# Opening credit on the result-ring semaphores of the expert loop, given by scatters that write no rows

A Trainium2 kernel in raw Bass, reviewed for correctness before it was run.

## The reference

~~~python
import numpy as np
import jax
import jax.numpy as jnp
def _softmax(x, axis=-1):
    return jax.nn.softmax(x, axis=axis)
def _gelu(x):
    return jax.nn.gelu(x, approximate=True)
def _silu(x):
    return jax.nn.silu(x)
def _sigmoid(x):
    return jax.nn.sigmoid(x)
def _layernorm(x, axis=-1, eps=1e-05):
    m = jnp.mean(x, axis=axis, keepdims=True)
    v = jnp.var(x, axis=axis, keepdims=True)
    return (x - m) / jnp.sqrt(v + eps)
def _scatter_add(tgt, idx, src, axis=0):
    return tgt.at[idx].add(src)
def _segment_sum(src, seg, n):
    return jax.ops.segment_sum(src, seg, n)
kernel_name = 'mk_audio_tower_d1_tok_aud1d512_r4_cd9c0c'
def setup_inputs(seed: int=0):
    np.random.seed(seed)
    _w = jnp.asarray
    def _rec_inputs():
        import jax
        import jax.numpy as jnp
        _rk = jax.random.key(seed)
        x = -0.000928989 + 1.00043 * jax.random.normal(jax.random.fold_in(_rk, 1), (4, 20000), jnp.float32)
        return x
    x = _rec_inputs()
    def _L0_tok_setup():
        import jax, jax.numpy as jnp
        import numpy as np
        SEG_LEN = 48
        STRIDE = SEG_LEN // 2
        CURVATURE = 1.0
        BALL_EPS = 0.004
        MIN_NORM = 1e-15
        key = jax.random.key(seed)
        k1, k2, k3 = jax.random.split(key, 3)
        B, L, D = (128, 2048, 128)
        x_raw = jax.random.normal(k1, (B, L), dtype=jnp.float32)
        W = jax.random.normal(k2, (SEG_LEN, D), dtype=jnp.float32) * (1.0 / np.sqrt(SEG_LEN))
        b = jax.random.normal(k3, (D,), dtype=jnp.float32) * 0.01
        effective_scale = jnp.ones((1,), dtype=jnp.float32)
        return {'x_raw': x_raw, 'W': W, 'b': b, 'effective_scale': effective_scale}
    _L0_tok_all = _L0_tok_setup()
    _L0_tok_in = {k: v for k, v in _L0_tok_all.items() if k in ('W', 'b', 'effective_scale')}
    del _L0_tok_all
    def _L0_attn_setup():
        import jax, jax.numpy as jnp
        import numpy as np
        SIZE = 128
        B, S = (8, 512)
        def _fourier_filter(xf, real, imag):
            w = real.astype(xf.dtype) + 1j * imag.astype(xf.dtype)
            return jnp.fft.ifft(xf * w[None, None, :], axis=-1).real
        key = jax.random.key(seed)
        kx, = jax.random.split(key, 1)
        x = jax.random.normal(kx, (B, S, SIZE), dtype=jnp.float32)
        return {'x': x, 'q_real': jnp.ones((SIZE,), jnp.float32), 'q_imag': jnp.zeros((SIZE,), jnp.float32), 'k_real': jnp.ones((SIZE,), jnp.float32), 'k_imag': jnp.zeros((SIZE,), jnp.float32), 'v_real': jnp.ones((SIZE,), jnp.float32), 'v_imag': jnp.zeros((SIZE,), jnp.float32)}
    _L0_attn_all = _L0_attn_setup()
    _L0_attn_in = {k: v for k, v in _L0_attn_all.items() if k in ('q_real', 'q_imag', 'k_real', 'k_imag', 'v_real', 'v_imag')}
    del _L0_attn_all
    def _L0_ffn_setup():
        import jax, jax.numpy as jnp
        import numpy as np
        TOP_K = 2
        key = jax.random.key(seed)
        ks = jax.random.split(key, 6)
        B, T, C, E, H = (4, 1024, 128, 8, 512)
        x = jax.random.normal(ks[0], (B, T, C), dtype=jnp.float32)
        W_router = jax.random.normal(ks[1], (C, E), dtype=jnp.float32) * 0.02
        W1 = jax.random.normal(ks[2], (E, C, H), dtype=jnp.float32) * 0.02
        b1 = jnp.zeros((E, H), dtype=jnp.float32)
        W2 = jax.random.normal(ks[3], (E, H, C), dtype=jnp.float32) * 0.02
        b2 = jnp.zeros((E, C), dtype=jnp.float32)
        return {'x': x, 'W_router': W_router, 'W1': W1, 'b1': b1, 'W2': W2, 'b2': b2}
    _L0_ffn_all = _L0_ffn_setup()
    _L0_ffn_in = {k: v for k, v in _L0_ffn_all.items() if k in ('W_router', 'W1', 'b1', 'W2', 'b2')}
    del _L0_ffn_all
    return {'x': x, 'L0_tok_W': _L0_tok_in['W'], 'L0_tok_b': _L0_tok_in['b'], 'L0_tok_effective_scale': _L0_tok_in['effective_scale'], 'L0_attn_q_real': _L0_attn_in['q_real'], 'L0_attn_q_imag': _L0_attn_in['q_imag'], 'L0_attn_k_real': _L0_attn_in['k_real'], 'L0_attn_k_imag': _L0_attn_in['k_imag'], 'L0_attn_v_real': _L0_attn_in['v_real'], 'L0_attn_v_imag': _L0_attn_in['v_imag'], 'L0_ffn_W_router': _L0_ffn_in['W_router'], 'L0_ffn_W1': _L0_ffn_in['W1'], 'L0_ffn_b1': _L0_ffn_in['b1'], 'L0_ffn_W2': _L0_ffn_in['W2'], 'L0_ffn_b2': _L0_ffn_in['b2']}
def reference(x, L0_tok_W, L0_tok_b, L0_tok_effective_scale, L0_attn_q_real, L0_attn_q_imag, L0_attn_k_real, L0_attn_k_imag, L0_attn_v_real, L0_attn_v_imag, L0_ffn_W_router, L0_ffn_W1, L0_ffn_b1, L0_ffn_W2, L0_ffn_b2):
    import jax
    import jax.numpy as jnp
    def _L0_tok_ref(x_raw, W, b, effective_scale):
        import jax, jax.numpy as jnp
        import numpy as np
        SEG_LEN = 48
        STRIDE = SEG_LEN // 2
        CURVATURE = 1.0
        BALL_EPS = 0.004
        MIN_NORM = 1e-15
        B, L = x_raw.shape
        seg_len, D = W.shape
        N = (L - seg_len) // STRIDE + 1
        idx = jnp.arange(N)[:, None] * STRIDE + jnp.arange(seg_len)[None, :]
        segs = x_raw[:, idx]
        z = jnp.einsum('bnl,ld->bnd', segs, W) + b
        scale = jnp.tanh(effective_scale[0])
        u = z * scale
        sqrt_c = jnp.sqrt(jnp.float32(CURVATURE))
        u_norm = jnp.maximum(jnp.linalg.norm(u, axis=-1, keepdims=True), MIN_NORM)
        y = jnp.tanh(sqrt_c * u_norm) * u / (sqrt_c * u_norm)
        y_norm = jnp.maximum(jnp.linalg.norm(y, axis=-1, keepdims=True), MIN_NORM)
        maxnorm = (1.0 - BALL_EPS) / sqrt_c
        y = jnp.where(y_norm > maxnorm, y / y_norm * maxnorm, y)
        return y
    def _L0_attn_ref(x, q_real, q_imag, k_real, k_imag, v_real, v_imag):
        import jax, jax.numpy as jnp
        import numpy as np
        SIZE = 128
        B, S = (8, 512)
        def _fourier_filter(xf, real, imag):
            w = real.astype(xf.dtype) + 1j * imag.astype(xf.dtype)
            return jnp.fft.ifft(xf * w[None, None, :], axis=-1).real
        xf = jnp.fft.fft(x, axis=-1)
        q = _fourier_filter(xf, q_real, q_imag).astype(x.dtype)
        k = _fourier_filter(xf, k_real, k_imag).astype(x.dtype)
        v = _fourier_filter(xf, v_real, v_imag).astype(x.dtype)
        scale = np.sqrt(SIZE).astype(np.float32)
        attn = jnp.einsum('bsd,btd->bst', q, k) / scale
        attn = jax.nn.softmax(attn, axis=-1)
        return jnp.einsum('bst,btd->bsd', attn, v)
    def _L0_ffn_ref(x, W_router, W1, b1, W2, b2):
        import jax, jax.numpy as jnp
        import numpy as np
        TOP_K = 2
        B, T, C = x.shape
        E = W_router.shape[1]
        x_flat = x.reshape(B * T, C)
        logits = x_flat @ W_router
        probs = jax.nn.softmax(logits, axis=-1)
        topk_p, topk_i = jax.lax.top_k(probs, TOP_K)
        topk_p = topk_p / topk_p.sum(axis=-1, keepdims=True)
        combine = (jax.nn.one_hot(topk_i, E, dtype=x_flat.dtype) * topk_p[..., None]).sum(axis=1)
        out = jnp.zeros_like(x_flat)
        for e in range(E):
            h = jax.nn.relu(x_flat @ W1[e] + b1[e])
            y = h @ W2[e] + b2[e]
            out = out + combine[:, e:e + 1] * y
        return out.reshape(B, T, C)
    h = _L0_tok_ref(x, L0_tok_W, L0_tok_b, L0_tok_effective_scale)
    h = h + _L0_attn_ref(_layernorm(h, axis=-1), L0_attn_q_real, L0_attn_q_imag, L0_attn_k_real, L0_attn_k_imag, L0_attn_v_real, L0_attn_v_imag)
    h = h + _L0_ffn_ref(_layernorm(h, axis=-1), L0_ffn_W_router, L0_ffn_W1, L0_ffn_b1, L0_ffn_W2, L0_ffn_b2)
    return h
_drawn_inputs = setup_inputs
def setup_inputs(seed=0):
    import zlib
    import numpy as np
    out = dict(_drawn_inputs(seed))
    spreads = {'L0_attn_q_real': (1.0, 0.6),
     'L0_attn_q_imag': (0.0, 2.0),
     'L0_attn_k_real': (1.0, 0.6),
     'L0_attn_k_imag': (0.0, 2.0),
     'L0_attn_v_real': (1.0, 0.2),
     'L0_attn_v_imag': (0.0, 0.1),
     'L0_ffn_b1': (0.0, 0.42),
     'L0_ffn_b2': (0.0, 0.1)}
    factors = {'L0_tok_b': 4.586}
    for name, (base, spread) in spreads.items():
        noise = np.random.default_rng([zlib.crc32(name.encode()), seed]).standard_normal(out[name].shape)
        drawn = base * np.exp(spread * noise) if base else spread * noise
        out[name] = jnp.asarray(drawn.astype(out[name].dtype))
    for name, factor in factors.items():
        out[name] = (out[name] * factor).astype(out[name].dtype)
    return out
~~~

## The kernel before

This version passed the check below.

Parts that the change does not touch are left out, as marked.

~~~python
from contextlib import ExitStack
import numpy as np
import concourse.bass as bass
from concourse import mybir
F32 = mybir.dt.float32
F16 = mybir.dt.float16
BF16 = mybir.dt.bfloat16
I32 = mybir.dt.int32
U32 = mybir.dt.uint32
ALU = mybir.AluOpType
ACT = mybir.ActivationFunctionType
AX = mybir.AxisListType.X
P = 128
B, L = 4, 20000
SEG, STRIDE = 48, 24
N = (L - SEG) // STRIDE + 1
T = -(-N // P)
LAST = N - (T - 1) * P
NP = T * P
KH = N // 2
NT = B * T
E, H = 8, 512
HC = H // P
K = SEG + 1
EPS_LN = 1e-5
MIN_NORM = 1e-15
MAX_NORM = 1.0 - 0.004
S = 2 * P
R = B * N + S
DUMMY = E * R
ROW = P + 2
NS = (2 * B * N + E * (S - 1)) // S
RING = 4
NOWHERE = 16384.0
WC = 512
NCH = 2 * E
GROUPS = [(c * T + a, c * T + z) for c in range(B) for a, z in ((0, 4), (4, T))]
NGR = len(GROUPS)
W_MAX0, W_SCALE, W_SPLIT0 = 0, 11, 12
def build(nc, x, wb, scale1, tables, filters, wr, w1, b1t, w2, b2, out):
    ctx = ExitStack()
    with ctx:
        def sb(name, shape, dt=F32):
            return ctx.enter_context(nc.sbuf_tensor(name, shape, dt))
        def sem(name):
            return ctx.enter_context(nc.semaphore(name))
        ps = ctx.enter_context(nc.psum_tensor("ps", [P, 8, 512], F32))
# ... lines 48 to 83 left out
        bst = sb("bst", [P, T, 6])
        f, frs = sb("f", [P, NT]), sb("frs", [P, NT])
        tmp = sb("tmp", [P, 5, NT])
        half_c, mhalf_c = sb("half_c", [P, T]), sb("mhalf_c", [P, T])
        th = sb("th", [P, 2])
        xn = sb("xn", [P, T, P])
        xTh, xTl = sb("xTh", [P, B * NP], F16), sb("xTl", [P, B * NP], F16)
        yTh, yTl = sb("yTh", [P, B * NP], F16), sb("yTl", [P, B * NP], F16)
        v32 = sb("v32", [P, NT, P])
        prob = sb("prob", [P, 2, NP])
        probT = sb("probT", [P, 2, NP])
        nmax, nbias, rsum, rinv = (sb(n, [P, 2]) for n in ("nmax", "nbias", "rsum", "rinv"))
        st6 = sb("st6", [P, 2, 6])
        h2mv = sb("h2mv", [P, NT, 2])
        veps, rstd = sb("veps", [P, NT]), sb("rstd", [P, NT])
        x2f = sb("x2f", [P, 2, P])
        rowA, rowB = sb("rowA", [P, NT, ROW]), sb("rowB", [P, NT, ROW])
        rows = (rowA, rowB)
        def halves(row):
            return row[:, :, 0:P].bitcast(F16)
        x2T = sb("x2T", [P, 2, 2 * P], F16)
        lg, top8 = sb("lg", [P, NT, E]), sb("top8", [P, NT, E])
        ix8 = sb("ix8", [P, NT, E], U32)
        ixf = sb("ixf", [P, NT, 2])
        gate = sb("gate", [P, 3, NT])
        GN = max(z - a for a, z in GROUPS)
        m12 = sb("m12", [P, 2, NT, E])
        mh = sb("mh", [P, NT, E], BF16)
        hist = sb("hist", [P, NGR, E])
        seen = sb("seen", [P, NGR + 1, E], BF16)
        posb = sb("posb", [P, GN, E])
        q12 = sb("q12", [P, 2, GN, E])
        slotf = sb("slotf", [P, 2, GN])
        slot = sb("slot", [P, 2, NT], I32)
        iota8, ebase = sb("iota8", [P, E]), sb("ebase", [P, E])
        stepno = sb("stepno", [P, NS])
        cntf, ntl, cum, one8 = (sb(n, [P, E]) for n in ("cntf", "ntl", "cum", "one8"))
        cnti, ntli = sb("cnti", [P, E], I32), sb("ntli", [P, E], I32)
        past, pastn = sb("past", [P, NS, E]), sb("pastn", [P, NS, E])
        ej, sj = sb("ej", [P, NS]), sb("sj", [P, NS])
        onehot = sb("onehot", [P, NS, E])
        nbp, nbs = sb("nbp", [P, NS, HC, E]), sb("nbs", [P, NS + 2, HC])
        tab_e = sb("tab_e", [P, NS + 3], I32)
        tab_row = sb("tab_row", [P, NS], I32)
        tab_pad = sb("tab_pad", [P, E], I32)
        pad_row = sb("pad_row", [P, 2, ROW])
        xin = sb("xin", [P, RING, 2, ROW])
        ixy = sb("ixy", [P, RING, 2], I32)
        wy = sb("wy", [P, RING, 2])
        xeT = sb("xeT", [P, 2, 2 * S], F16)
        yb = sb("yb", [P, RING, 2, P])
        hu = v32[:].rearrange("p t d -> p (t d)")[:, 0:2 * HC * S].rearrange("p (u c) -> p u c", u=2)
        huh = xTh[:, 0:2 * HC * S].rearrange("p (u c) -> p u c", u=2)
        hul = xTl[:, 0:2 * HC * S].rearrange("p (u c) -> p u c", u=2)
        yin = [prob[:].rearrange("p a c -> p (a c)").rearrange("p (t k d) -> p t k d", t=T, k=2),
               probT[:].rearrange("p a c -> p (a c)").rearrange("p (t k d) -> p t k d", t=T, k=2)]
        xbuf = nc.dram_tensor("xbuf", [DUMMY + S, ROW], F32, kind="Internal").ap()
        ybuf = nc.dram_tensor("ybuf", [2 * B * N, P], F32, kind="Internal").ap()
        (ld_tab, ld_wb, ld_filt, ld_small, ld_w1, ld_w2, st_out) = map(sem, (
            "ld_tab", "ld_wb", "ld_filt", "ld_small", "ld_w1", "ld_w2", "st_out"))
        ld_seg = [sem(f"ld_seg{b}") for b in range(B)]
        (filt_ready, filt_mm, filt_cp, mx_ready, mx_red, splits_ready, ident_ready, c_mm, c_row, pool_c,
         ones_seg, pad_const, w_scaled, wh_ready, wl_ready) = map(sem, (
             "filt_ready", "filt_mm", "filt_cp", "mx_ready", "mx_red", "splits_ready", "ident_ready",
             "c_mm", "c_row", "pool_c", "ones_seg", "pad_const", "w_scaled", "wh_ready", "wl_ready"))
# ... lines 149 to 168 left out
        yin_ready = [sem(f"yin_ready{b}") for b in range(B)]
        yb_free = [sem(f"yb_free{r}") for r in range(RING)]
        C_G, C_V, C_R, C_1, C_2, C_B = range(6)
        TAIL = 6
# ... lines 173 to 176 left out
        NSTEP = NT + TAIL + 2
        block = ctx.enter_context(nc.Block())
        @block.sync
        def _(sp):
            sp.dma_start(tab[:], tables).then_inc(ld_tab, 16)
            sp.dma_start(filt[:], filters).then_inc(ld_filt, 16)
            for b in range(B):
                sp.dma_start(seg[:, b, 0:T - 1, 0:SEG],
                             bass.AP(tensor=x.tensor, offset=b * L,
                                     ap=[[STRIDE, P], [STRIDE * P, T - 1], [1, SEG]])).then_inc(ld_seg[b], 16)
                if b == 0:
                    sp.wait_ge(ones_seg, 1)
                sp.dma_start(seg[0:LAST, b, T - 1, 0:SEG],
                             bass.AP(tensor=x.tensor, offset=b * L + STRIDE * P * (T - 1),
                                     ap=[[STRIDE, LAST], [1, SEG]])).then_inc(ld_seg[b], 16)
                if b == 0:
                    sp.dma_start(wb_sb[:], wb).then_inc(ld_wb, 16)
# ... lines 194 to 198 left out
            def store_pad(row0):
                sp.dma_start(xbuf[row0, :].rearrange("(p j) d -> p j d", j=2), pad_row[:])\
                    .then_inc(pads_stored, 16)
            sp.wait_ge(pad_const, 1)
# ... lines 203 to 206 left out
                if g == NGR // 2:
                    sp.wait_ge(c_row, 1)
                    for k in range(3):
                        sp.dma_start(c3[k:k + 1, :], c3row[:, k, :]).then_inc(c3_ready, 16)
            sp.wait_ge(table_ready, 1)
            for e in range(E):
                row = sp.value_load(tab_pad[0:1, e:e + 1], min_val=0, max_val=DUMMY - S)
                store_pad(bass.ds(row, S))
            def load_rows(i, u, row0):
                n = RING * i + u
                sp.wait_ge(xe_mm, n + 1)
                sp.wait_ge(ix_ready, n + 1)
                sp.wait_ge(wy_ready, n + 1)
                sp.dma_start(xin[:, u % RING, :, :],
                             xbuf[row0, :].rearrange("(p j) d -> p j d", j=2)).then_inc(xin_ready[u % RING], 16)
            def row_of(n):
                return bass.ds(sp.value_load(tab_row[0:1, n], min_val=0, max_val=DUMMY), S)
            sp.wait_ge(pads_stored, 16 * (E + 1))
            sp.wait_ge(dispatched, 16 * 2 * NT)
            load_rows(0, 0, row_of(slice(0, 1)))
            with sp.Fori(0, (NS - 1) // RING) as i:
                for u in range(1, RING + 1):
                    load_rows(i, u, row_of(bass.ds(RING * i + u, 1)))
            for n in range(NS, NS + 2):
                load_rows(0, n, slice(DUMMY, DUMMY + S))
            def load_results(b):
                src = ybuf[2 * N * b:2 * N * (b + 1), :].rearrange("(n k) d -> n (k d)", k=2)
                dst = yin[b % 2].rearrange("p i k d -> p i (k d)")
                sp.dma_start(dst[:, 0:T - 1, :], src[0:N - LAST, :].rearrange("(i p) d -> p i d", p=P))\
                    .then_inc(yin_ready[b], 16)
                sp.dma_start(dst[0:LAST, T - 1, :], src[N - LAST:N, :]).then_inc(yin_ready[b], 16)
            for r in range(RING):
                sp.wait_ge(yb_free[r], 32 * len(range(r, NS, RING)))
            load_results(0)
            load_results(1)
            for b in range(B):
                sp.wait_ge(out_ready, b + 1)
                if b + 2 < B:
                    load_results(b + 2)
                sp.dma_start(out[b, 0:N - LAST, :].rearrange("(i p) d -> p i d", p=P),
                             h[:, b * T:b * T + T - 1, :]).then_inc(st_out, 16)
                sp.dma_start(out[b, N - LAST:N, :], h[0:LAST, b * T + T - 1, :]).then_inc(st_out, 16)
            sp.wait_ge(st_out, 32 * B)
        @block.gpsimd
        def _(pool):
            pool.memset(seg[:, :, T - 1, :], 0.0)
            pool.memset(mx_part[:], 0.0)
            pool.drain()
            pool.memset(seg[:, :, :, SEG:K], 1.0).then_inc(ones_seg, 1)
            pool.memset(half_c[:], 0.5)
            pool.memset(mhalf_c[:], -0.5).then_inc(pool_c, 1)
            pool.wait_ge(mx_ready, 1)
            pool.partition_all_reduce(mx_all[:, C_G:C_1], mx_part[:, C_G:C_1], P,
                                      bass.bass_isa.ReduceOp.max).then_inc(mx_red, 1)
            def norm(b):
                c = slice(b * T, (b + 1) * T)
                pool.wait_ge(sq_in, b + 1)
                pool.tensor_tensor(tmp[:, 1, c], tmp[:, 0, c], half_c[:], ALU.pow).then_inc(sq_ready, 1)
            def inverse(b):
                c = slice(b * T, (b + 1) * T)
                pool.wait_ge(var1_ready, b + 1)
                pool.tensor_tensor(tmp[:, 4, c], tmp[:, 3, c], mhalf_c[:], ALU.pow).then_inc(inv1_ready, 1)
            def embed(b):
                c = slice(b * T, (b + 1) * T)
                pool.wait_ge(xn_ready, b + 1)
                pool.tensor_tensor(h[:, c, :], h[:, c, :], f[:, c].unsqueeze(2).broadcast_to([P, T, P]),
                                   ALU.mult).then_inc(h_ready, 1)
            norm(0)
            norm(1)
            inverse(0)
            norm(2)
            inverse(1)
            norm(3)
            inverse(2)
            inverse(3)
            for b in range(B):
                embed(b)
            pool.memset(prob[:, :, N:NP], 0.0)
            pool.memset(ones[:], 1.0)
            pool.memset(one8[:], 1.0)
            pool.memset(c3[:], 0.0)
            pool.memset(mh[:], 0.0)
            pool.memset(seen[:], 0.0)
            pool.memset(pad_row[:], 0.0)
            pool.memset(slot[:], 2 * DUMMY)
            pool.memset(tab_e[:], 0)
            pool.memset(nbs[:, NS:NS + 2, :], 0.0)
            exact = dict(allow_small_or_imprecise_dtypes=True)
            pool.iota(iota8[:], pattern=[[1, E]], base=0, channel_multiplier=0, **exact)
            pool.iota(ebase[:], pattern=[[R, E]], base=0, channel_multiplier=0, **exact)
            pool.iota(stepno[:], pattern=[[1, NS]], base=0, channel_multiplier=0, **exact)
            for b in range(B):
                for k in range(2):
                    pool.iota(rows[k][:, b * T:b * T + T, ROW - 1], pattern=[[2 * P, T]], base=2 * N * b + k,
                              channel_multiplier=2, **exact)
            pool.drain().then_inc(pool_c, 1)
            pool.memset(pad_row[:, :, ROW - 1], NOWHERE)
            pool.drain().then_inc(pad_const, 1)
            for free in (xe_mm, ix_ready, wy_ready):
                pool.sem_inc(free, RING)
            todo = [(g, t, k) for g, (a, z) in enumerate(GROUPS) for t in range(a, z) for k in range(2)]
            def dispatch():
                g, t, k = todo.pop(0)
                if (t, k) == (GROUPS[g][0], 0):
                    pool.wait_ge(slot_ready, g + 1)
                    pool.wait_ge(dup_ready[g], 16)
                pool.indirect_dma_start(
                    xbuf, bass.IndirectOffsetOnAxis(ap=slot[:, k, t:t + 1], axis=0), rows[k][:, t, :], None,
                    bounds_check=DUMMY - 1, oob_is_err=False).then_inc(dispatched, 16)
            for t in range(NT):
                pool.wait_ge(var_ready, t + 1)
                pool.tensor_scalar(veps[:, t:t + 1], h2mv[:, t, 1:2], EPS_LN, 1.0, ALU.add, ALU.mult)
                pool.drain()
                pool.tensor_tensor(rstd[:, t:t + 1], veps[:, t:t + 1], mhalf_c[:, 0:1], ALU.pow)\
                    .then_inc(rstd_ready, 1)
                if t == W_MAX0 + 8:
                    pool.wait_ge(mx_ready, 2)
                    pool.partition_all_reduce(mx_all[:, C_1:], mx_part[:, C_1:], P,
                                              bass.bass_isa.ReduceOp.max).then_inc(mx_red, 1)
                for _ in range(2):
                    if GROUPS[todo[0][0]][1] + TAIL + 1 <= t:
                        dispatch()
            while todo:
                dispatch()
            def give_back(i, u):
                n = RING * i + u
                for j in range(2):
                    pool.wait_ge(y_ready, 2 * n + j + 1)
                    pool.sem_inc(y_seen, 1)
                    pool.indirect_dma_start(
                        ybuf, bass.IndirectOffsetOnAxis(ap=ixy[:, u % RING, j:j + 1], axis=0),
                        yb[:, u % RING, j, :], None,
                        bounds_check=2 * B * N - 1, oob_is_err=False).then_inc(yb_free[u % RING], 16)
            give_back(0, 0)
            with pool.Fori(0, (NS - 1) // RING) as i:
                for u in range(1, RING + 1):
                    give_back(i, u)
        @block.scalar
        def _(act):
            def seg_copy(b):
                act.wait_ge(segT_mm, b + 1)
                if b >= 2:
                    act.wait_ge(z_mm, b - 1)
                nc.scalar.copy(segT[:, b % 2, :], banks(4 * (b % 2), NP)[0:K, :]).then_inc(segT_ready, 1)
            def z_copy(b):
                act.wait_ge(z_mm, b + 1)
                nc.scalar.copy(h[:, b * T:b * T + T, :].rearrange("p t d -> p (t d)"),
                               banks(2, NP)).then_inc(z_ready, 1)
            def tanh_norm(b):
                act.wait_ge(clamp_ready, b + 1)
                nc.scalar.activation(tmp[:, 2, b * T:b * T + T], tmp[:, 1, b * T:b * T + T], ACT.Tanh)\
                    .then_inc(tanh_ready, 1)
            def project(b):
                cols = slice(b * NP, (b + 1) * NP)
                act.wait_ge(xT_mm, b + 1)
                nc.scalar.copy(xTh[:, cols], banks(4, NP)).then_inc(xTh_ready, 1)
                if b + 1 < B:
                    tanh_norm(b + 1)
                act.wait_ge(y_mm, b + 1)
                nc.scalar.copy(yTh[:, cols].rearrange("p (k c) -> p k c", k=2),
                               ps[:, 6:8, 0:NP // 2]).then_inc(yh_ready, 1)
                act.wait_ge(v_mm, b + 1)
                nc.scalar.activation(v32[:, b * T:b * T + T, :].rearrange("p t d -> p (t d)"), banks(0, NP),
                                     ACT.Copy, scale=inv2[:, C_V:C_V + 1]).then_inc(v_ready, 1)
            act.wait_ge(ld_wb, 32)
            nc.scalar.activation(th[:, 0:1], sc_in[:], ACT.Tanh).then_inc(scale_ready, 1)
            seg_copy(0)
# ... lines 374 to 380 left out
            z_copy(3)
            act.wait_ge(splits_ready, 1)
            for b in range(B):
                project(b)
            def softmax_exp(t):
                u = t % 2
                act.wait_ge(nb_ready, t + 1)
                if t >= 2:
                    act.wait_ge(pT_mm, t - 1)
                    act.wait_ge(o_used, t - 1)
                nc.scalar.activation(prob[:, u, 0:N].rearrange("p (k c) -> p k c", k=2),
                                     ps[:, 2 * u:2 * u + 2, 0:KH], ACT.Exp, bias=nbias[:, u:u + 1],
                                     scale=inv_s[:], accum_out=rsum[:, u:u + 1]).then_inc(p_ready, 1)
            softmax_exp(0)
            for t in range(NSTEP):
                m = t - 4
                if 0 <= m < NT:
                    act.wait_ge(x2_ready, m + 1)
                    nc.scalar.copy(halves(rowA)[:, m, 0:P], x2f[:, m % 2, :]).then_inc(x2h_ready, 1)
                m = t - 5
                if 0 <= m < NT:
                    act.wait_ge(x2T_mm, m + 1)
                    nc.scalar.copy(x2T[:, m % 2, :], ps[:, 7, 0:P].bitcast(F16)).then_inc(x2T_ready, 1)
                if t < NT:
                    act.wait_ge(pT_mm, t + 1)
                    if t >= 2:
                        act.wait_ge(o_mm, t - 1)
                    nc.scalar.copy(probT[:, t % 2, :], banks(4, NP)).then_inc(pT_ready, 1)
                if t + 1 < NT:
                    softmax_exp(t + 1)
                if 0 <= m < NT:
                    act.wait_ge(lg_mm, m + 1)
                    nc.scalar.copy(lg[:, m, :], ps[:, 5, NP - 512:NP - 512 + E]).then_inc(lg_ready, 1)
                for g in route_steps(t)[0]:
                    a, z = GROUPS[g]
                    act.wait_ge(d_ready, g + 1)
                    nc.scalar.activation(gate[:, 1, a:z], gate[:, 0, a:z], ACT.Exp,
                                         scale=inv2[:, C_R:C_R + 1]).then_inc(e_ready, 1)
                k = t - W_SPLIT0
                if 0 <= k < NCH:
                    if k == 0:
                        act.wait_ge(w_scaled, 1)
                        act.wait_ge(c_mm, 1)
                    if k >= 2:
                        act.wait_ge(wl_ready, k - 1)
                    c = C_1 if k < E else C_2
                    nc.scalar.activation(w_hi[k], raw[k], ACT.Copy, scale=sc2[:, c:c + 1]).then_inc(wh_ready, 1)
            def take_rows(i, u):
                n = RING * i + u
                act.wait_ge(xe_mm, n + 1 + RING)
                nc.scalar.copy(xeT[:, u % 2, :], ps[:, 4 + u % 2, 0:S].bitcast(F16)).then_inc(xe_ready, 1)
            def high(i, u):
                n = RING * i + u
                for q in range(2):
                    act.wait_ge(hu_ready, 2 * n + q + 1)
                    nc.scalar.copy(huh[:, u % 2, q * 2 * S:(q + 1) * 2 * S],
                                   hu[:, u % 2, q * 2 * S:(q + 1) * 2 * S]).then_inc(huh_ready, 1)
            def weigh(i, u):
                n = RING * i + u
                act.wait_ge(e_mm, n + 1)
                act.wait_ge(wy_ready, n + 1 + RING)
                act.wait_ge(yb_free[u % RING], 32 * (i + u // RING))
                for j in range(2):
                    nc.scalar.activation(yb[:, u % RING, j, :], ps[:, 6 + u % 2, j * P:(j + 1) * P], ACT.Copy,
                                         scale=wy[:, u % RING, j:j + 1]).then_inc(y_ready, 1)
            take_rows(0, 0)
            take_rows(0, 1)
            high(0, 0)
            act.wait_ge(h_mm, 2)
            take_rows(0, 2)
            high(0, 1)
            weigh(0, 0)
            with act.Fori(0, (NS - 1) // RING) as i:
                for u in range(1, RING + 1):
                    take_rows(i, u + 2)
                    high(i, u + 1)
                    weigh(i, u)
        @block.vector
        def _(dve):
            own = nc.vector
            dve.wait_ge(ld_tab, 16)
            dve.wait_ge(ld_filt, 16)
            own.tensor_scalar(filt[:], filt[:], 1.0 / P, None, ALU.mult)
            dve.drain()
            own.tensor_scalar(fneg[:], filt[:, 1:6:2], -1.0, None, ALU.mult)
            for q in range(3):
                own.tensor_scalar(fa[:, q, :], cos_t, filt[:, 2 * q:2 * q + 1], None, ALU.mult)
                own.tensor_scalar(fb[:, q, :], sin_t, filt[:, 2 * q:2 * q + 1], None, ALU.mult)
            dve.drain()
            for q in range(3):
                own.scalar_tensor_tensor(fa[:, q, :], sin_t, fneg[:, q:q + 1], fa[:, q, :], ALU.mult, ALU.add)
                own.scalar_tensor_tensor(fb[:, q, :], cos_t, filt[:, 2 * q + 1:2 * q + 2], fb[:, q, :],
                                         ALU.mult, ALU.add)
            dve.drain().then_inc(filt_ready, 1)
# ... lines 475 to 488 left out
            def make_scales(c):
                own.tensor_scalar(mx_all[:, c], mx_all[:, c], 2.0 ** -40, None, ALU.max)
                dve.drain()
                bits = mx_all[:, c].bitcast(I32)
                own.tensor_scalar(bits, bits, 0x7F800000, None, ALU.bitwise_and)
                dve.drain()
                own.tensor_scalar(sc2[:, c].bitcast(I32), bits, -1.0, float((254 + 14) << 23), ALU.mult, ALU.add)
                dve.drain()
                own.reciprocal(inv2[:, c], sc2[:, c])
                dve.drain()
            def split(hi, lo, full, c):
                own.tensor_scalar(hi[:], full[:], sc2[:, c:c + 1], None, ALU.mult)
                dve.drain()
                own.scalar_tensor_tensor(lo[:], full[:], sc2[:, c:c + 1], hi[:], ALU.mult, ALU.subtract)
# ... lines 503 to 520 left out
            def ball(b):
# ... lines 522 to 525 left out
                dve.drain()
                own.tensor_scalar(t1, t1, MIN_NORM, None, ALU.max)
                dve.drain().then_inc(clamp_ready, 1)
                own.reciprocal(t3, t1)
# ... lines 530 to 534 left out
                dve.drain()
                own.tensor_scalar(fb_, fb_, MIN_NORM, None, ALU.max)
                dve.drain()
                own.reciprocal(fb_, fb_)
# ... lines 539 to 546 left out
                dve.drain()
                own.tensor_scalar(t3, t3, EPS_LN, None, ALU.add)
                dve.drain().then_inc(var1_ready, 1)
            def first_norm(b):
# ... lines 551 to 570 left out
            dve.wait_ge(mx_red, 1)
            own.tensor_scalar(mx_all[:, 0:C_1], mx_all[:, 0:C_1], float(P), None, ALU.mult)
            dve.drain()
            make_scales(slice(C_G, C_1))
            own.tensor_scalar(inv_s[:], inv2[:, C_G:C_G + 1], float(1.0 / np.sqrt(P).astype(np.float32)), None,
                              ALU.mult)
            split(gh, gl, g32, C_G)
# ... lines 578 to 602 left out
            def row_bias(t):
                u = t % 2
                own.tensor_scalar(nbias[:, u:u + 1], nmax[:, u:u + 1], inv_s[:], -1.0, ALU.mult, ALU.mult)\
                   .then_inc(nb_ready, 1)
            def bc(ap, n):
                return ap.unsqueeze(2).broadcast_to([P, n, E])
            def tiles_of(a, z):
                if z % T:
# ... lines 611 to 616 left out
            for t in range(NSTEP):
# ... lines 618 to 638 left out
                for g in second:
# ... lines 640 to 645 left out
                    dve.wait_ge(e_ready, g + 1)
                    own.tensor_scalar(gate[:, 2, a:z], gate[:, 1, a:z], 1.0, None, ALU.add)
                done = dve.drain()
                if first:
# ... lines 650 to 713 left out
                if t == W_SCALE:
                    dve.wait_ge(mx_red, 2)
                    own.tensor_scalar(mx_all[:, C_1:C_1 + 1], mx_all[:, C_1:C_1 + 1], float(P), None, ALU.mult)
                    dve.drain()
                    own.tensor_tensor(mx_all[:, C_1:C_1 + 1], mx_all[:, C_1:C_1 + 1], mx_all[:, C_B:C_B + 1],
# ... lines 719 to 731 left out
                if t == W_SCALE + 1:
                    own.tensor_scalar(crow[:], crow[:], sc12[0:1, :], None, ALU.mult)
                if t in (W_SCALE + 2, W_SCALE + 4, W_SCALE + 6):
                    part = (t - W_SCALE - 2) // 2
# ... lines 736 to 742 left out
            cnt = ps[:, 6, 0:E]
            own.tensor_scalar(cnti[:], cnt, float(S - 1), None, ALU.add)
            own.tensor_tensor(tab_pad[:], cnt, ebase[:], ALU.add)
            dve.drain()
            own.tensor_scalar(ntli[:], cnti[:], S.bit_length() - 1, None, ALU.logical_shift_right)
            dve.drain()
            own.tensor_copy(ntl[:], ntli[:])
            dve.drain()
            own.tensor_tensor_scan(cum[:], one8[:], ntl[:], 0.0, ALU.mult, ALU.add)
            dve.drain()
            n_e = [P, NS, E]
            own.tensor_tensor(past[:], cum[:].unsqueeze(1).broadcast_to(n_e), stepno[:].unsqueeze(2).broadcast_to(n_e),
                              ALU.is_le)
# ... lines 756 to 759 left out
            own.reduce_sum(sj[:], pastn[:], AX)
            own.tensor_scalar(tab_e[:, 0:NS], ej[:], float(E - 1), None, ALU.min)
            dve.drain()
            own.tensor_tensor(sj[:], stepno[:], sj[:], ALU.subtract)
            own.tensor_scalar(ej[:], ej[:], float(R), None, ALU.mult)
            dve.drain()
            own.scalar_tensor_tensor(sj[:], sj[:], float(S), ej[:], ALU.mult, ALU.add)
            dve.drain()
            own.tensor_scalar(tab_row[:], sj[:], float(DUMMY), None, ALU.min)
            dve.drain().then_inc(table_ready, 1)
            own.tensor_copy(ej[:], tab_e[:, 0:NS])
            dve.drain()
            own.tensor_tensor(onehot[:], iota8[:].unsqueeze(1).broadcast_to(n_e), ej[:].unsqueeze(2).broadcast_to(n_e),
                              ALU.is_equal)
            dve.drain()
            for c in range(HC):
                own.tensor_tensor(nbp[:, :, c, :], onehot[:],
                                  nb1[:].rearrange("p (e c) -> p c e", c=HC)[:, c, :].unsqueeze(1).broadcast_to(n_e),
                                  ALU.mult)
            dve.drain()
            own.reduce_sum(nbs[:, 0:NS, :], nbp[:], AX)
            dve.drain()
            def hidden(i, u, at):
                n = RING * i + u
                for q in range(2):
                    dve.wait_ge(h_mm, 2 * n + q + 1)
                    own.tensor_tensor(
                        hu[:, u % 2, q * 2 * S:(q + 1) * 2 * S].rearrange("p (c n) -> p c n", c=2),
                        ps[:, 2 * (u % 2) + q, :].rearrange("p (c n) -> p c n", c=2),
                        nbs[:, at, 2 * q:2 * q + 2].rearrange("p a c -> p (a c)").unsqueeze(2)
                        .broadcast_to([P, 2, S]),
                        ALU.max).then_inc(hu_ready, 1)
            def low(i, u):
                n = RING * i + u
                for q in range(2):
                    c = slice(q * 2 * S, (q + 1) * 2 * S)
                    dve.wait_ge(huh_ready, 2 * n + q + 1)
                    own.tensor_tensor(hul[:, u % 2, c], hu[:, u % 2, c], huh[:, u % 2, c], ALU.subtract)\
                       .then_inc(hul_ready, 1)
            def take_meta(i, u):
                n = RING * i + u
                dve.wait_ge(xin_ready[u % RING], 16 * (i + u // RING) + 16)
                dve.wait_ge(yb_free[u % RING], 32 * (i + u // RING))
                own.tensor_copy(ixy[:, u % RING, :], xin[:, u % RING, :, ROW - 1]).then_inc(ix_ready, 1)
                own.tensor_scalar(wy[:, u % RING, :], xin[:, u % RING, :, P], inv12[:], None, ALU.mult)\
                   .then_inc(wy_ready, 1)
            take_meta(0, 0)
            hidden(0, 0, slice(0, 1))
            low(0, 0)
            hidden(0, 1, slice(1, 2))
            take_meta(0, 1)
            low(0, 1)
            with dve.Fori(0, (NS - 1) // RING) as i:
                for u in range(1, RING + 1):
                    n = RING * i + u
                    hidden(i, u + 1, bass.ds(n + 1, 1))
                    take_meta(i, u + 1)
                    low(i, u + 1)
            for b in range(B):
                dve.wait_ge(yin_ready[b], 32)
                parts = ((slice(0, P), slice(0, T - 1)), (slice(0, LAST), slice(T - 1, T)))
                for k in range(2):
                    for p_, i_ in parts:
                        hb = h[p_, b * T + i_.start:b * T + i_.stop, :]
                        own.tensor_tensor(hb, hb, yin[b % 2][p_, i_, k, :], ALU.add)
                    dve.drain()
                dve.drain().then_inc(out_ready, 1)
        @block.tensor
        def _(pe):
            mm = nc.tensor.matmul
            def three(out_ap, lhs, rhs):
                (lh, ll), (rh, rl) = lhs, rhs
                mm(out_ap, lh, rh, start=True, stop=False)
                mm(out_ap, lh, rl, start=False, stop=False)
                return mm(out_ap, ll, rh, start=False, stop=True)
            def windows(b):
                pe.wait_ge(ld_seg[b], 32)
# ... lines 837 to 873 left out
            for q in range(2):
                mm(ps[:, 6, q * P:q * P + P], fa[:, q, :], cos_t, start=True, stop=False)
                mm(ps[:, 6, q * P:q * P + P], fb[:, q, :], sin_t, start=False, stop=True)
            mm(ps[:, 6, 2 * P:3 * P], cos_t, fa[:, 2, :], start=True, stop=False)
            mm(ps[:, 6, 2 * P:3 * P], sin_t, fb[:, 2, :], start=False, stop=True).then_inc(filt_mm, 1)
            pe.wait_ge(ones_seg, 1)
            windows(0)
# ... lines 881 to 918 left out
            for t in range(NSTEP):
# ... lines 920 to 930 left out
                for g in route_steps(t)[1]:
# ... lines 932 to 935 left out
                    pos = ps[:, 6, P:P + n * E].rearrange("p (n e) -> p n e", e=E)
                    mm(pos, trib[:], mh[:, a:z, :], start=True, stop=False)
                    for j in range(1, n):
                        mm(pos[:, j:, :], ones[:], mh[:, a + j - 1:a + j, :].broadcast_to([P, n - j, E]),
                           start=False, stop=False)
                    mm(pos, ones[:], seen[:, g:g + 1, :].broadcast_to([P, n, E]), start=False, stop=True)\
                        .then_inc(pos_mm, 1)
                if t + 2 < NT:
# ... lines 944 to 986 left out
            def up(i, u, e):
# ... lines 988 to 990 left out
                for c in range(HC):
                    w = weights_at(e, 0) + c * P
                    last = three(ps[:, 2 * (u % 2) + c // 2, (c % 2) * S:(c % 2 + 1) * S],
                                 (wall16[:, bass.ds(w, P)], wall16[:, bass.ds(w + WC, P)]), (xh, xl))
                    if c % 2:
                        last.then_inc(h_mm, 1)
            def down(i, u, e):
                n = RING * i + u
                y = [ps[:, 6 + u % 2, j * P:(j + 1) * P] for j in range(2)]
                mm(ps[:, 6 + u % 2, 0:S].rearrange("p (j c) -> p j c", j=2), ones[:],
                   c3[:, bass.ds(e * P, P)].unsqueeze(1).broadcast_to([P, 2, P]), start=True, stop=False)
                for c in range(HC):
                    if c % 2 == 0:
                        pe.wait_ge(huh_ready, 2 * n + c // 2 + 1)
                        pe.wait_ge(hul_ready, 2 * n + c // 2 + 1)
                    w = weights_at(e, E) + c * P
                    whi, wlo = wall16[:, bass.ds(w, P)], wall16[:, bass.ds(w + WC, P)]
                    for j in range(2):
                        hid = slice(c * S + j * P, c * S + (j + 1) * P)
                        mm(y[j], huh[:, u % 2, hid], whi, start=False, stop=False)
                        mm(y[j], hul[:, u % 2, hid], whi, start=False, stop=False)
                    for j in range(2):
                        hid = slice(c * S + j * P, c * S + (j + 1) * P)
                        last = mm(y[j], huh[:, u % 2, hid], wlo, start=False, stop=(c == HC - 1 and j == 1))
                last.then_inc(e_mm, 1)
            def expert_of(n):
# ... lines 1017 to 1026 left out
            down(0, 0, e0)
            with pe.Fori(0, (NS - 1) // RING) as i:
                e_down = expert_of(bass.ds(RING * i + 1, 1))
                for u in range(1, RING + 1):
                    n = RING * i + u
                    e_up = expert_of(bass.ds(n + 1, 1))
                    turn(i, u + 2)
                    up(i, u + 1, e_up)
                    down(i, u, e_down)
                    e_down = e_up
def _tables():
    k = np.arange(P)
    a = 2 * np.pi * ((k[:, None] * k[None, :]) % P) / P
    tri = (k[:, None] < k[None, :]).astype(np.float64)
    return np.concatenate([np.cos(a), np.sin(a), np.eye(P), tri], 1).astype(np.float32)
def kernel(**inputs):
# ... lines 1043 to 1045 left out
    ins = {
        "x": a["x"],
        "wb": np.concatenate([a["L0_tok_W"], a["L0_tok_b"][None]], 0),
        "scale": np.repeat(a["L0_tok_effective_scale"][None], P, 0),
        "tables": _tables(),
        "filters": np.stack([a["L0_attn_" + n] for n in ("q_real", "q_imag", "k_real", "k_imag", "v_real", "v_imag")], 1),
# ... lines 1052 to 1057 left out
    ins = {k: np.ascontiguousarray(v) for k, v in ins.items()}
    nc = bacc.Bacc("TRN2", target_bir_lowering=False, num_devices=1)
    aps = [nc.dram_tensor("in_" + k, v.shape, F32, kind="ExternalInput").ap() for k, v in ins.items()]
    out = nc.dram_tensor("out", (B, N, P), F32, kind="ExternalOutput").ap()
# ... lines 1062 to 1065 left out
~~~

## The change

Each slot of the four-deep result ring gets one opening count of 16 on its `yb_free` semaphore. The count comes from an indirect DMA whose 128 indices all lie past the bounds check, so it moves no row into `ybuf`. Every wait on `yb_free` in the scalar, vector and sync streams rises by the same 16. The first use of a slot thereby waits for a real completion instead of the value 0, and later uses keep their spacing of 32 per trip.

~~~diff
--- before.py
+++ after.py
@@ -112,8 +112,9 @@
         hist = sb("hist", [P, NGR, E])
         seen = sb("seen", [P, NGR + 1, E], BF16)
         posb = sb("posb", [P, GN, E])
         q12 = sb("q12", [P, 2, GN, E])
+        nowhere = sb("nowhere", [P, 1], I32)
         slotf = sb("slotf", [P, 2, GN])
         slot = sb("slot", [P, 2, NT], I32)
         iota8, ebase = sb("iota8", [P, E]), sb("ebase", [P, E])
         stepno = sb("stepno", [P, NS])
@@ -235,9 +236,9 @@
                 sp.dma_start(dst[:, 0:T - 1, :], src[0:N - LAST, :].rearrange("(i p) d -> p i d", p=P))\
                     .then_inc(yin_ready[b], 16)
                 sp.dma_start(dst[0:LAST, T - 1, :], src[N - LAST:N, :]).then_inc(yin_ready[b], 16)
             for r in range(RING):
-                sp.wait_ge(yb_free[r], 32 * len(range(r, NS, RING)))
+                sp.wait_ge(yb_free[r], 16 + 32 * len(range(r, NS, RING)))
             load_results(0)
             load_results(1)
             for b in range(B):
                 sp.wait_ge(out_ready, b + 1)
@@ -289,8 +290,9 @@
             pool.memset(seen[:], 0.0)
             pool.memset(pad_row[:], 0.0)
             pool.memset(slot[:], 2 * DUMMY)
             pool.memset(tab_e[:], 0)
+            pool.memset(nowhere[:], int(NOWHERE))
             pool.memset(nbs[:, NS:NS + 2, :], 0.0)
             exact = dict(allow_small_or_imprecise_dtypes=True)
             pool.iota(iota8[:], pattern=[[1, E]], base=0, channel_multiplier=0, **exact)
             pool.iota(ebase[:], pattern=[[R, E]], base=0, channel_multiplier=0, **exact)
@@ -303,8 +305,12 @@
             pool.memset(pad_row[:, :, ROW - 1], NOWHERE)
             pool.drain().then_inc(pad_const, 1)
             for free in (xe_mm, ix_ready, wy_ready):
                 pool.sem_inc(free, RING)
+            for r in range(RING):
+                pool.indirect_dma_start(
+                    ybuf, bass.IndirectOffsetOnAxis(ap=nowhere[:], axis=0), pad_row[:, 0, 0:P], None,
+                    bounds_check=2 * B * N - 1, oob_is_err=False).then_inc(yb_free[r], 16)
             todo = [(g, t, k) for g, (a, z) in enumerate(GROUPS) for t in range(a, z) for k in range(2)]
             def dispatch():
                 g, t, k = todo.pop(0)
                 if (t, k) == (GROUPS[g][0], 0):
@@ -438,9 +444,9 @@
             def weigh(i, u):
                 n = RING * i + u
                 act.wait_ge(e_mm, n + 1)
                 act.wait_ge(wy_ready, n + 1 + RING)
-                act.wait_ge(yb_free[u % RING], 32 * (i + u // RING))
+                act.wait_ge(yb_free[u % RING], 32 * (i + u // RING) + 16)
                 for j in range(2):
                     nc.scalar.activation(yb[:, u % RING, j, :], ps[:, 6 + u % 2, j * P:(j + 1) * P], ACT.Copy,
                                          scale=wy[:, u % RING, j:j + 1]).then_inc(y_ready, 1)
             take_rows(0, 0)
@@ -798,9 +804,9 @@
                        .then_inc(hul_ready, 1)
             def take_meta(i, u):
                 n = RING * i + u
                 dve.wait_ge(xin_ready[u % RING], 16 * (i + u // RING) + 16)
-                dve.wait_ge(yb_free[u % RING], 32 * (i + u // RING))
+                dve.wait_ge(yb_free[u % RING], 32 * (i + u // RING) + 16)
                 own.tensor_copy(ixy[:, u % RING, :], xin[:, u % RING, :, ROW - 1]).then_inc(ix_ready, 1)
                 own.tensor_scalar(wy[:, u % RING, :], xin[:, u % RING, :, P], inv12[:], None, ALU.mult)\
                    .then_inc(wy_ready, 1)
             take_meta(0, 0)
~~~

## The check

The check is the build for the chip, then a run in the instruction-level simulator with its race detector on. The run must end, and the outputs must be finite and agree with the reference within bounds. The ways it can end:

A. it passes
B. a data race: two accesses to the same memory (SBUF, PSUM or DRAM) that nothing orders, a PSUM bank conflict among them
C. a semaphore race: a wait that different increments can meet, or an increment or clear that is not ordered with a wait and can change what the wait sees
D. deadlock or hang: instructions wait on each other for ever, whether the build finds the cycle, the simulator stops, or the run times out
E. NaN or inf turns up in an output or on the way
F. wrong values: finite, but they differ from the reference by more than the check allows
G. a read of memory that was never written or still holds another tile's data, or an access out of bounds
H. the build refuses the kernel: no space, an operand or instruction that the hardware rules do not allow, or a check of the builder such as low-precision accumulation
I. the chip stops the program with an error

## The review, before the run

The constants are N=832, T=7, NT=28, 2·B·N=6656, DUMMY=28672, NS=33 and RING=4. The loops run `(NS - 1) // RING` = 8 trips of u=1..4, covering steps 1 to 32, with step 0 peeled.

**Counts on `yb_free`.**
- Each slot receives 16 from its opening scatter. Each later step adds 2·16 in `give_back`.
- Slot 0 serves steps 0,4,…,32, nine in all, and ends at 16+288=304. Slots 1 to 3 serve eight steps each and end at 272.
- The sync wait `16 + 32 * len(range(r, NS, RING))` asks for exactly these totals.
- Step m waits for `32 * (m // 4) + 16`, the opening count plus both scatters of every earlier step on that slot.
- The furthest vector wait is `take_meta(7, 5)`, step 33 on slot 1: 32·8+16=272. Steps 1 to 29 supply it, so it can be met.
- `weigh` stops at step 32, which asks for 32·8+16=272 on slot 0. Steps 0 to 28 supply that.

**Can another increment meet a wait early?** The scatters of step m need `y_ready`, which comes from `weigh(m)`. That waits for `wy_ready` at m+1+RING, which `take_meta(m)` raises only after its own `yb_free` wait. So at the first wait of 16 only the opening scatter can have counted. At 48 only that scatter and both scatters of the first step can have. Each wait equals the whole sum issued so far, so partial counts from two DMAs in flight cannot satisfy it.

**Operands of the new scatters.**
- `nowhere` is filled by `pool.memset(nowhere[:], int(NOWHERE))` ahead of the drain that raises `pool_c`.
- `pad_row` is zeroed before that drain, and its last column is set before the drain that raises `pad_const`. The scatters are issued on the same engine after both drains. This same-engine ordering has no semaphore wait and depends on the drain covering the later DMA.
- The source `pad_row[:, 0, 0:P]` is initialised. Sync only reads it, and nothing writes it later.
- Nothing else writes `nowhere`.

**Destination.** 16384 exceeds the bound 6655, so all rows are skipped and no `ybuf` row changes. `load_results` also waits for the opening counts. Even if the checker counted all of `ybuf` as written, the final reads would be ordered. The four opening scatters are mutually unordered, but the two scatters of one `give_back` already were.

**Does a scatter with every row skipped still signal?** The passing version already relied on this. Steps past the last real tile read the pad rows at DUMMY, whose last column is NOWHERE. Their results are scattered with every index out of range, and sync waits for them. All 33 steps would be real only if nearly every expert count were just above a multiple of 256.

**Deadlock.** The opening scatters come after the last setup drain and before the `var_ready` loop, with no wait in front of them. They need nothing from vector or scalar. Pool issues them long before the expert loop asks for 16.

**Shapes and build.** The index is an int32 [128,1], like `slot[:, k, t:t+1]`. The source is [128,128] fp32, like `yb[:, u % RING, j, :]`. The wait expression has the form already used for `xin_ready`, `16 * (i + u // RING) + 16`. No semaphore is added. SBUF grows by 4 bytes per partition before any padding. The tensors shown come to about 120 KB, and the omitted ones push the total towards the usable 208 KiB, so space is tight but a tiny tile should fit.

**Unaffected.** `pool_c`, `pad_const`, `xe_mm`, `ix_ready` and `wy_ready` keep their counts. PSUM use and arithmetic do not change.

**Least trust.** The drain is the only thing ordering the memsets of `nowhere` and `pad_row` before a DMA on the same queue. Next is a possible `yb_free` wait in the omitted lines. Every visible wait was raised, and a completion drain followed by in-order issue should be enough.

Chances: A 90%, B 3%, C 2%, D 1%, E 0.5%, F 0.5%, G 1%, H 1.5%, I 0.5%.

Forecast: A.

## The result

The version passed the check.

## Which parts matter

Each of these was run through the same check:

- the change without its part at lines 239 to 239 (from `sp.wait_ge(yb_free[r], 32 * len(range(r, NS, RING)))`) of the kernel before: failed with a semaphore race ("SemaphoreRace: SP (I-337) waits for semaphore $203 yb_free0 >= 288, which can be met by Pool (I-813) (incremented it to 256), Pool (I-820) (incremented it to 272), Pool (I-813) (incremented it to 288) and also by Pool (I-813) (incremented it to 256), Pool (I-820) (incremented it to 272), Pool (I-820) (incremented it to 304): on hardware the wait may pass after either.")
- the change without its part at lines 307 to 307 (from `todo = [(g, t, k) for g, (a, z) in enumerate(GROUPS) for t in range(a,`) of the kernel before: deadlocked ("DeadlockException: Deadlock detected! / simulate(): machine quiescent with 15 timeline(s) still parked — deadlock: /   core 0 I-1277: parked on SemWait { wait: SyncWait { sync_type: semaphore, id: 192, ant_name: Some("hu_ready"), wait_mode: sem_ge_imm, wait_value: Some(1), wait_reg: None }, receive_overhead_ns: 8 }")
- the change without its part at lines 442 to 442 (from `act.wait_ge(yb_free[u % RING], 32 * (i + u // RING))`) of the kernel before: passed the check

## Why

The change adds 16 to each slot's `yb_free` at the start and 16 to each wait. It holds because every wait still asks for the whole sum that can have been issued by then.

**Sync's final wait.** With NS=33 and RING=4, slot 0 serves steps 0, 4, …, 32. Its total is 16 + 9·32 = 304; slots 1 to 3 end at 272. `sp.wait_ge(yb_free[r], 16 + 32 * len(range(r, NS, RING)))` asks for exactly that.

The run that kept the old wait decides this place. Sync then asked for 288 on slot 0, and the tool reported that the wait "can be met by" different increments. After the opening 16 and the 224 of steps 0 to 24, step 28 brings the count to 256 and 272. Step 32, the u=4 pass of the last trip, issues two more scatters, and either one alone reaches a sum of 288. The wait could thus end with one scatter still in flight, and `load_results` would read `ybuf` too early. By the same count, slots 1 to 3 would have been short by 16 too; the tool named slot 0.

**The opening scatters.** The run without them deadlocked.
- Vector: `take_meta(0, 0)` comes before `hidden(0, 0)`. It asks `yb_free[0]` for 16.
- Scalar: `high(0, 0)` comes before `weigh(0, 0)`. It waits for `hu_ready` at 1, which `hidden(0, 0)` raises.
- Pool: `give_back(0, 0)` waits for `y_ready`, which `weigh(0, 0)` raises, before it issues the first scatter that counts on `yb_free[0]`.

So vector waits for pool, pool for scalar, and scalar for vector. The printed park on `hu_ready` at 1 fits scalar's place in this ring; the other fourteen parked timelines are not printed.

**Vector's wait.** `take_meta(m)` asks for `32 * (m // 4) + 16`. The scatters of step m cannot run ahead of it. They need `y_ready` from `weigh(m)`, which waits for `wy_ready` at m+1+RING, and `take_meta(m)` raises that only after its own wait. Leaving this one wait at the old number was not run. By count, step 4 would ask for 32 when the opening scatter and two scatters of step 0 can give 48. Either of the two could meet it, which is the shape of fault the tool reported for sync.

**Scalar's wait.** `weigh` with the old number passed. Just before, `act.wait_ge(wy_ready, n + 1 + RING)` already orders it behind `take_meta(n)`, which has seen the full 32·(n//4)+16. A lower threshold there is already met and ambiguous to nobody. This part keeps the numbers uniform but does not decide the check.

**Operands and destination.** `nowhere` and `pad_row` are filled before `pool.drain().then_inc(pad_const, 1)`, and the scatters follow on the same engine. The index 16384 exceeds `bounds_check=2 * B * N - 1`, which is 6655, so no row moves. An index inside the bound would have put zeros into a row of `ybuf`; not run.

**Not settled.** The version before passed without any opening count on `yb_free`, so no run shows a fault that this change mends. No run isolates the drains, the index value or the rise in `take_meta`.

## On a chip

The pass does not show on silicon that a scatter with all rows skipped raises its semaphore by the full 16: the Trainium skill, in "DMA: Bandwidth & Descriptors", says that all 16 engines post on this path whatever the transfer shape, but it does not speak of a transfer with every row out of bounds. It also leaves open whether the drain alone makes `nowhere` and `pad_row` visible to the scatters, since the skill's "GPSIMD Engine Reference" says consecutive Pool instructions are no barrier between cores and advises a wait on the producer's semaphore, and the code has only the drain there, which by the skill's "PSUM — Partial Sum Buffer" waits for the engine to go fully idle.

## The review in hindsight

The forecast was right, and the step that decided it is the sentence "Each wait equals the whole sum issued so far, so partial counts from two DMAs in flight cannot satisfy it." The run with the old sync wait failed on exactly that property, and the total of 304 given in the review for slot 0 is the one the tool's numbers lead to.

The deadlock paragraph asked whether the opening scatters could be blocked and found no wait in front of them; that holds from the last setup drain on, though the Pool stream waits earlier, for instance in `embed` on `xn_ready`, as it did before the change. It did not spell out what would happen if they were missing, and that run deadlocked, by the code in a cycle through `take_meta(0, 0)`.

One conclusion was left undrawn. The review stated that `weigh` waits for `wy_ready`, which `take_meta` raises after its own `yb_free` wait. From that it follows that the raised wait in `weigh` is redundant, and the run with the old number there passed. The review placed least trust in the drain; the pass raises no objection there, and no run tests it separately.

## What to carry to other kernels

When a semaphore raised by DMAs that can be in flight together gets an opening credit, raise every wait that is not already covered by another one, and check that none of them can be met by one set of increments and also by another, as is the case when each asks for the full sum that can have been issued by then. A threshold left one DMA short does not merely pass early: with two scatters in flight, either can meet it, and for sync's wait here the detector reported a semaphore race. If waits are raised and the credit is missing, look for a ring in which the first real increment lies behind the first wait.
